# A change to a kernel

A Trainium2 kernel in Tile. Each change is traced through the code before it is run; then its result is given, and at the end why.

## The inputs

From the reference program:

~~~python
kernel_name = 'mk_conv_attn_hybrid_d4_conv_nchw128_9806b4'
~~~

The reference program's inputs, by name, type and shape:

~~~text
x: float32 [4, 128, 64, 64]
L0_conv_w_value: float32 [128, 128]
L0_conv_b_value: float32 [128]
L0_conv_w_off: float32 [128, 256]
L0_conv_b_off: float32 [256]
L0_conv_w_out: float32 [128, 128]
L0_conv_b_out: float32 [128]
L0_conv_bn_gamma: float32 [128]
L0_conv_bn_beta: float32 [128]
L0_conv_bn_mean: float32 [128]
L0_conv_bn_var: float32 [128]
L1_conv_lin1_w: float32 [128, 128]
L1_conv_lin1_b: float32 [128]
L1_conv_dw_w: float32 [128, 1, 3, 3]
L1_conv_dw_b: float32 [128]
L1_conv_fc_in_w: float32 [128, 32]
L1_conv_mam_in_w: float32 [2, 32, 257]
L1_conv_mam_conv_w: float32 [2, 192, 4]
L1_conv_mam_conv_b: float32 [2, 192]
L1_conv_mam_dt_bias: float32 [2, 1]
L1_conv_mam_A_log: float32 [2, 1]
L1_conv_mam_D: float32 [2, 1]
L1_conv_mam_norm_w: float32 [2, 64]
L1_conv_mam_out_w: float32 [2, 64, 32]
L1_conv_fc_out_w: float32 [32, 128]
L1_conv_bn_g: float32 [128]
L1_conv_bn_b: float32 [128]
L1_conv_conv4_w: float32 [128, 128]
L1_conv_conv4_b: float32 [128]
L2_attn_theta_attn: float32 [8]
L2_attn_phi_ffn: float32 [8]
L2_attn_w1: float32 [2048, 8]
L2_attn_b1: float32 [2048]
L2_attn_w2: float32 [128, 2048]
L2_attn_b2: float32 [128]
L2_attn_gamma1: float32 [128]
L2_attn_beta1: float32 [128]
L2_attn_gamma2: float32 [128]
L2_attn_beta2: float32 [128]
L2_ffn_router_w: float32 [128, 8]
L2_ffn_router_b: float32 [8]
L2_ffn_expert_w: float32 [8, 128, 128]
L2_ffn_expert_b: float32 [8, 128]
L3_attn_W1: float32 [256, 16]
L3_attn_b1: float32 [16]
L3_attn_w2: float32 [16, 1]
L3_attn_b2: float32 [1]
L3_ffn_router_w: float32 [128, 8]
L3_ffn_router_b: float32 [8]
L3_ffn_expert_w: float32 [8, 128, 128]
L3_ffn_expert_b: float32 [8, 128]
~~~

## The kernel

This version passes the check below. Parts that the changes do not touch are left out, as marked.

~~~python
from contextlib import ExitStack
import concourse.bass as bass
import concourse.tile as tile
from concourse import mybir
from concourse.masks import make_identity
from concourse._compat import with_exitstack
F32 = mybir.dt.float32
I32 = mybir.dt.int32
AF = mybir.ActivationFunctionType
ALU = mybir.AluOpType
AX = mybir.AxisListType
PSUM = bass.MemoryType.PSUM
DRAM = bass.MemoryType.DRAM
P = 128
NB = 4
HW = 64
L = HW * HW
NT = L // P
# ... lines 19 to 23 left out
NE = 8
# ... lines 25 to 45 left out
    at, out = 0, {}
# ... lines 47 to 64 left out
class Kernel:
    def __init__(self, ctx, tc, ins, out):
        self.tc, self.nc, self.ins, self.out = tc, tc.nc, ins, out
        nc = self.nc
        self.const = ctx.enter_context(tc.tile_pool(name="const", bufs=1))
        self.X = self.const.tile([P, NB * L], F32, name="X")
# ... lines 71 to 78 left out
        self.eps5 = self.const.tile([P, 1], F32, name="eps5")
# ... lines 80 to 86 left out
    def load(self, pool, name, shape, view=None, eng=None):
# ... lines 88 to 90 left out
    def layer0(self):
        tc, nc, X = self.tc, self.nc, self.X
# ... lines 93 to 96 left out
        TG = 4
# ... lines 98 to 102 left out
        with ExitStack() as outer:
            fp = outer.enter_context(tc.tile_pool(name="d0x", bufs=1))
            over = fp.tile([1, 1], I32, name="over")
            with ExitStack() as ctx:
                cp = ctx.enter_context(tc.tile_pool(name="d0c", bufs=1))
                sm = ctx.enter_context(tc.tile_pool(name="d0s", bufs=3))
                vp = ctx.enter_context(tc.tile_pool(name="d0v", bufs=1))
                wp = ctx.enter_context(tc.tile_pool(name="d0w", bufs=1))
                qp = ctx.enter_context(tc.tile_pool(name="d0q", bufs=2))
# ... lines 112 to 130 left out
                for dst, src, st in ((w, w_off, 32), (brow, self.row("b_off"), 27)):
                    d5 = dst[:, P:].rearrange("p (a x y g) -> p a x y g", a=3, x=3, y=3)
                    s3 = src.rearrange("p (g j) -> p j g", j=st)
                    for a in range(3):
                        for kx in range(3):
                            j0, step = (2 * kx + a, 6) if a < 2 else (18 + kx, 3)
# ... lines 137 to 211 left out
                    rstd = sm.tile([P, 1], F32, name="rstd", bufs=1)
# ... lines 213 to 236 left out
                def tents(om, m, r):
                    D = 2 * r + 1
                    o = om[:, 0:18 * m]
                    tent = wp.tile([P, D, 18 * m], F32, name=f"tent{r}", tag="tent")
                    ab = wp.tile([P, 18 * m], F32, name=f"ab{r}", tag="t0")
                    for d in range(-r, r + 1):
                        if abs(d) == r:
                            k = R2 + r - 1
                            nc.scalar.activation(tent[:, d + r, :], o, AF.Relu, bias=shift[:, k:k + 1],
                                                 scale=float(d // r))
                        else:
                            nc.scalar.activation(ab, o, AF.Abs, bias=shift[:, d + R2:d + R2 + 1])
                            nc.scalar.activation(tent[:, d + r, :], ab, AF.Relu, bias=self.ones[:, 0:1],
                                                 scale=-1.0)
                    return tent
                def weights(om, tent, wt, m, r):
                    D = 2 * r + 1
# ... lines 254 to 257 left out
                    C = 3 * m
                    Q = wp.tile([P, D, N, C], F32, name=f"Q{r}", tag="Q")
                    def product(out, kx, d0, d1):
                        sh = [P, D, d1 - d0, C]
# ... lines 262 to 269 left out
                    t0 = wp.tile([P, D, D, C], F32, name=f"t0{r}", tag="t0")
                    product(t0, 1, 0, D)
                    add(Q[:, :, 1:D + 1, :], Q[:, :, 1:D + 1, :], t0)
                    t1 = wp.tile([P, D, D - 2, C], F32, name=f"t1{r}", tag="t0")
# ... lines 274 to 420 left out
                def multiply(i, s):
                    pr = qp.tile([P, W, TG * P], F32, name="pr")
# ... lines 423 to 437 left out
                def cast(i):
                    at_ = wp.tile([P, TG * P], F32, name="at_")
                    for k in range(TG):
                        ks = slice(k * P, (k + 1) * P)
                        nc.scalar.activation(at_[:, ks], sums[i][:, ks], AF.Copy,
                                             scale=fine[:, i * TG + k:i * TG + k + 1])
# ... lines 444 to 578 left out
    def layer0_gather(self):
        tc, nc, X = self.tc, self.nc, self.X
# ... lines 581 to 584 left out
        with ExitStack() as ctx:
            cp = ctx.enter_context(tc.tile_pool(name="l0c", bufs=1))
            sm = ctx.enter_context(tc.tile_pool(name="l0s", bufs=2))
            qp = ctx.enter_context(tc.tile_pool(name="l0q", bufs=3))
# ... lines 589 to 660 left out
                rstd = sm.tile([P, 1], F32, name="rstd")
# ... lines 662 to 762 left out
    def layer1(self, after):
        tc, X = self.tc, self.X
# ... lines 765 to 767 left out
        GS = NT // NG
        dram = after.enter_context(tc.tile_pool(name="l1d", bufs=1, space=DRAM))
        ga = after.enter_context(tc.tile_pool(name="l1a", bufs=1))
        with ExitStack() as ctx:
            cp = ctx.enter_context(tc.tile_pool(name="l1c", bufs=1))
            sp = ctx.enter_context(tc.tile_pool(name="l1s", bufs=2))
# ... lines 774 to 813 left out
            sh = [P, GS, 2]
# ... lines 815 to 986 left out
            def skips(g):
                q = groups[g]
                xv = q.tm[:, :, 0:128].rearrange("p j (d e) -> p j d e", d=2)
                for dr in range(2):
                    nc.scalar.activation(xv[:, :, dr, :], xv[:, :, dr, :], AF.Copy,
                                         scale=self.row("D")[:, dr:dr + 1])
# ... lines 993 to 1051 left out
            def behind(n, p):
# ... lines 1053 to 1067 left out
                for k in range(2):
# ... lines 1069 to 1071 left out
                    yss.append(ys)
                yield
                turned = []
                for k in range(2):
# ... lines 1076 to 1081 left out
                    turned.append(yT)
                    yield
                for k in range(2):
# ... lines 1085 to 1087 left out
                    nc.vector.bn_stats(bst[:, NG * n + ks[k], :], ps)
# ... lines 1089 to 1096 left out
            for G in range(-AHEAD, N + 1):
# ... lines 1098 to 1105 left out
                if G >= 1 and i >= NG // 2:
                    backs.append(behind(n, NG - 1 - i))
# ... lines 1108 to 1110 left out
                for j in range(GS):
                    if now is not None and j == 0:
# ... lines 1113 to 1123 left out
                    if last is not None and j == 0:
# ... lines 1125 to 1154 left out
                    if now is not None and not product:
# ... lines 1156 to 1159 left out
                    if nxt is not None and j == 1:
                        lines(*nxt)
                    if last is not None and j == 2:
# ... lines 1163 to 1165 left out
                    for b in list(backs):
                        if next(b, b) is b:
# ... lines 1168 to 1176 left out
            nc.scalar.activation(sc, mv[:, 1:2], AF.Sqrt, bias=self.eps5)
            nc.vector.reciprocal(sc, sc)
# ... lines 1179 to 1186 left out
    def ln_stats(self, pool, t, g, tag=""):
        nc = self.nc
        st = pool.tile([P, g, 6], F32, name="ln_st")
        for k in range(g):
            nc.vector.bn_stats(st[:, k, :], t[:, k, :])
        mean = pool.tile([P, g], F32, name=f"ln_mean{tag}")
        rstd = pool.tile([P, g], F32, name=f"ln_rstd{tag}")
        d = pool.tile([P, g], F32, name="ln_d")
        nc.vector.tensor_add(mean, st[:, :, 1], st[:, :, 4])
        nc.vector.tensor_scalar(mean, mean, 0.5, None, ALU.mult)
# ... lines 1197 to 1200 left out
        nc.scalar.activation(rstd, rstd, AF.Sqrt, bias=self.eps5, scale=1.0 / P)
        nc.vector.reciprocal(rstd, rstd)
        return mean, rstd
    def ln(self, pool, dst, t, g):
        mean, rstd = self.ln_stats(pool, t, g)
        for k in range(g):
            self.nc.vector.tensor_scalar(dst[:, k, :], t[:, k, :], mean[:, k:k + 1], rstd[:, k:k + 1],
                                         ALU.subtract, ALU.mult)
    def ln_scalar(self, pool, dst, t, g):
        nc = self.nc
        mean, rstd = self.ln_stats(pool, t, g)
        nmr = pool.tile([P, g], F32, name="ln_nmr")
        nc.vector.scalar_tensor_tensor(nmr, mean, -1.0, rstd, ALU.mult, ALU.mult)
        for k in range(g):
            nc.scalar.activation(dst[:, k, :], t[:, k, :], AF.Identity, bias=nmr[:, k:k + 1],
                                 scale=rstd[:, k:k + 1])
    def cos(self, pool, dst, src, shape, name):
        nc = self.nc
        k = pool.tile(shape, F32, name=f"{name}_k")
# ... lines 1220 to 1224 left out
        nc.scalar.activation(dst, dst, AF.Sin, bias=self.halfpi, scale=-1.0)
    def layer2(self):
        tc = self.tc
        nc = self.nc
        GT, NG = 8, NB * NT // 8
        T = self.X.rearrange("p (t c) -> p t c", c=P)
        with ExitStack() as ctx:
            cp = ctx.enter_context(tc.tile_pool(name="l2c", bufs=1))
            ap = ctx.enter_context(tc.tile_pool(name="l2a", bufs=2))
            sm = ctx.enter_context(tc.tile_pool(name="l2s", bufs=2))
            hp = ctx.enter_context(tc.tile_pool(name="l2h", bufs=12))
            pq = ctx.enter_context(tc.tile_pool(name="l2pq", bufs=1, space=PSUM))
            ph = ctx.enter_context(tc.tile_pool(name="l2ph", bufs=4, space=PSUM))
            pf = ctx.enter_context(tc.tile_pool(name="l2pf", bufs=2, space=PSUM))
            pt = ctx.enter_context(tc.tile_pool(name="l2pt", bufs=1, space=PSUM))
# ... lines 1240 to 1256 left out
            def stream(g):
                return T[:, g * GT:(g + 1) * GT, :]
# ... lines 1259 to 1261 left out
            def gate(k):
                if k < NK_:
# ... lines 1264 to 1269 left out
                    S.activation(x, ps, AF.Sigmoid, bias=gate_b)
                    V.scalar_tensor_tensor(self.X[:, ks], x, 1.0, self.X[:, ks], ALU.add, ALU.mult)
                if k >= 2:
                    ps = ph.tile([P, 512], F32, name="psf", tag="phh")
                    for v in range(4):
                        c = (k - 2) * 512 + v * P
                        nc.tensor.transpose(ps[:, v * P:(v + 1) * P], self.X[:, c:c + P], self.ident)
                    S.copy(self.X[:, (k - 2) * 512:(k - 1) * 512], ps)
            st = {}
            def moments(name, g, t, lo, hi):
                if lo == 0:
                    st[name, g] = sm.tile([P, GT, 6], F32, name=f"st{name}")
                for k in range(lo, hi):
                    V.bn_stats(st[name, g][:, k, :], t[:, k, :])
            def variance(name, g):
                s = st[name, g]
                mean = sm.tile([P, GT], F32, name=f"mean{name}")
                rstd = sm.tile([P, GT], F32, name=f"rstd{name}")
                d = sm.tile([P, GT], F32, name=f"d{name}")
                V.tensor_add(mean, s[:, :, 1], s[:, :, 4])
                V.tensor_scalar(mean, mean, 0.5, None, ALU.mult)
# ... lines 1291 to 1294 left out
                st[name, g] = mean, rstd
            def root(name, g):
                rstd = st[name, g][1]
                S.activation(rstd, rstd, AF.Sqrt, bias=self.eps5, scale=1.0 / P)
            def mapped(name, g, dst, t):
                mean, rstd = st.pop((name, g))
                V.reciprocal(rstd, rstd)
                for k in range(GT):
                    V.tensor_scalar(dst[:, k, :], t[:, k, :], mean[:, k:k + 1], rstd[:, k:k + 1],
# ... lines 1304 to 1309 left out
            def cosine(x):
                S.activation(x, x, AF.Abs)
                S.activation(x, x, AF.Sin, bias=self.halfpi, scale=-1.0)
# ... lines 1313 to 1357 left out
            def fed(g, h):
                st["ff", g, h] = hp.tile([P, 512], F32, name="ff", bufs=2)
                S.activation(st["ff", g, h], st.pop(("pff", g, h)), AF.Identity, bias=self.col("ffn_b2"))
# ... lines 1361 to 1368 left out
            def d_ready(g):
                mean, rstd = st["D", g]
                V.reciprocal(rstd, rstd)
                V.scalar_tensor_tensor(mean, mean, -1.0, rstd, ALU.mult, ALU.mult)
            def d_norm(g, h):
# ... lines 1374 to 1376 left out
                for k in range(4 * h, 4 * h + 4):
                    S.activation(st["u2", g][:, k, :], st["x1", g][:, k, :], AF.Identity, bias=nmr[:, k:k + 1],
                                 scale=rstd[:, k:k + 1])
# ... lines 1380 to 1385 left out
            def hidden(g, h, m):
                phs = []
                for k in range(NK):
# ... lines 1389 to 1391 left out
                    phs.append(phh)
                return phs
            def rectify(g, h, m, phs, on_vector):
                hids = []
                for k in range(NK):
# ... lines 1397 to 1400 left out
                    else:
                        S.activation(hid, phs[k], AF.Relu, bias=b1[:, f:f + 1])
                    hids.append(hid)
# ... lines 1404 to 1411 left out
            def on(g, step, *args):
                if 0 <= g < NG:
                    step(*([g] + list(args)))
            GATES, LAST_GATES = (0, 1, 1, 1, 2, 2, 2, 2), (0, 1, 1, 1, 2, 2, 1, 0)
            ON_VECTOR = ((0, 1, 3), (1,), (1,), (1, 3), (1,), (1,), (1, 3), (1,))
            def slot(p, s):
# ... lines 1418 to 1424 left out
                if phs is not None:
# ... lines 1426 to 1432 left out
                if s == 0:
                    on(a, lambda g: moments("A", g, stream(g), 0, GT))
# ... lines 1435 to 1441 left out
                elif s == 2:
                    on(d, lambda g: moments("D", g, st["x1", g], 4, GT))
                    on(d, lambda g: variance("D", g))
                    on(b, lambda g: moments("B", g, st["u", g], 0, 4))
                elif s == 3:
                    on(b, lambda g: moments("B", g, st["u", g], 4, GT))
                    on(b, lambda g: variance("B", g))
                    for name, g in (("D", d), ("A", a), ("B", b)):
                        on(g, lambda g: root(name, g))
# ... lines 1451 to 1457 left out
                elif s == 6:
# ... lines 1459 to 1461 left out
                    on(p, lambda g: moments("D", g, st["x1", g], 0, 4))
# ... lines 1463 to 1466 left out
            for _ in range(4):
                gate(next(steps))
            for p in range(-3, NG + 1):
                for s in range(8):
                    slot(p, s)
                    for _ in range(GATES[s] if p < -1 else LAST_GATES[s] if p < 0 else 0):
                        gate(next(steps))
    def moe_load(self, ctx, layer):
        cp = ctx.enter_context(self.tc.tile_pool(name=f"m{layer}w", bufs=1, side="right" if layer == 2 else None))
        rw = self.load(cp, f"router_w{layer}", [P, NE], eng=self.nc.sync)
        ew = self.load(cp, f"expert_w{layer}", [P, NE * P], eng=self.nc.sync)
        self.moe_maps[layer] = rw, ew
    def moe_prepare(self, ctx, layer):
        tc, nc = self.tc, self.nc
        LAST = P - 1
        rw, ew = self.moe_maps[layer]
        cp = ctx.enter_context(tc.tile_pool(name=f"m{layer}r", bufs=1))
        rws = cp.tile([P, 4, P], F32, name="rws")
        self.moe_maps[layer] = ew, rws
        with tc.tile_pool(name=f"m{layer}i", bufs=1) as ip, \
                tc.tile_pool(name=f"m{layer}j", bufs=1, space=PSUM) as pp:
            last = ip.tile([P, P], F32, name="last")
            nc.vector.tensor_copy(last, self.ident[:, LAST:P].to_broadcast([P, P]))
            ps = pp.tile([P, NE * P], F32, name="pse")
            for h in range(2):
                nc.tensor.matmul(ps[:, 512 * h:512 * (h + 1)], last, ew[:, 512 * h:512 * (h + 1)],
                                 start=True, stop=True)
            nc.vector.tensor_sub(ew, ew, ps)
            ps = pp.tile([P, NE], F32, name="psw")
            nc.tensor.matmul(ps, last, rw, start=True, stop=True)
            nc.vector.tensor_sub(rw, rw, ps)
            nc.sync.dma_start(ew[LAST:P, :], self.ins[f"expert_b{layer}"].rearrange("e c -> (e c)").unsqueeze(0))
            nc.sync.dma_start(rw[LAST:P, :], self.ins["rows"][ROW[f"router_b{layer}"]].unsqueeze(0))
            nc.vector.memset(rws, 0.0)
            for j in range(4):
                nc.vector.tensor_copy(rws[:, j, 32 * j:32 * j + NE], rw)
    def moe(self, layer):
        tc = self.tc
        SIZES = [8, 8] + [16] * 7
        T = self.X.rearrange("p (t c) -> p t c", c=P)
        LAST = P - 1
        with ExitStack() as ctx:
            cp = ctx.enter_context(tc.tile_pool(name=f"m{layer}c", bufs=1))
            sm = ctx.enter_context(tc.tile_pool(name=f"m{layer}s", bufs=2))
            vp = ctx.enter_context(tc.tile_pool(name=f"m{layer}v", bufs=3))
# ... lines 1512 to 1518 stand in the diff
            vs = [cp.tile([P, 16, P], F32, name=f"v{i}") for i in range(2)]
            for v in vs:
                nc.gpsimd.memset(v[:, :, LAST:P], 1.0)
            ri = cp.tile([P, NE], I32, name="ri")
            rank = cp.tile([P, NE], F32, name="rank")
            nc.gpsimd.iota(ri, pattern=[[-1, NE]], base=NE, channel_multiplier=0)
            nc.vector.tensor_copy(rank, ri)
            first = [sum(SIZES[:i]) for i in range(len(SIZES))]
# ... lines 1527 to 1549 stand in the diff
                n, t0 = SIZES[i], first[i]
                nmr, rstd = st.pop(("norm", i))
                v = vs[i % 2]
                vT = vp.tile([P, 16, P], F32, name="vT")
                psl = pl.tile([P, 512], F32, name="psl")
                def product(h):
                    nc.tensor.matmul(psl, rws[:, h, :], vT[:, 4 * h:4 * h + 4, :].rearrange("p t c -> p (t c)"),
                                     start=h == 0, stop=h == n // 4 - 1)
                for h in range(n // 4):
                    for k in range(4 * h, 4 * h + 4):
                        nc.scalar.activation(v[:, k, 0:LAST], T[:, t0 + k, 0:LAST], AF.Identity,
                                             bias=nmr[:, k:k + 1], scale=rstd[:, k:k + 1])
                        if k % 2:
                            yield
                    if h:
                        product(h - 1)
                    ps = pv.tile([P, 512], F32, name="psv", tag="psv")
                    for k in range(4):
                        nc.tensor.transpose(ps[:, k * P:(k + 1) * P], v[:, 4 * h + k, :], self.ident)
                    nc.scalar.copy(vT[:, 4 * h:4 * h + 4, :].rearrange("p t c -> p (t c)"), ps)
                yield
                product(n // 4 - 1)
                lT = sm.tile([P, 512], F32, name="lT")
                nc.scalar.copy(lT, psl)
                st["logits", i] = vT, lT
                yield
            def gates(i):
                n = SIZES[i]
                vT, lT = st.pop(("logits", i))
                ps = pv.tile([P, 4, 4, 32], F32, name="psg", tag="psv")
                for k in range(4):
                    nc.tensor.transpose(ps[:, k].rearrange("p j e -> p (j e)"), lT[:, k * P:(k + 1) * P], self.ident)
                quads = [P, n // 4, 4, NE]
                sh = [P, n, NE]
# ... lines 1584 to 1623 stand in the diff
                vT, gate = st["gates", i]
                t0 = first[i] + 2 * s
                x = xp.tile([P, 2, NE, P], F32, name="x")
# ... lines 1627 to 1645 stand in the diff
                nc.gpsimd.tensor_tensor(T[:, t0:t0 + 2, :], T[:, t0:t0 + 2, :], x[:, :, 0, :], ALU.add)
            def flip(q):
                ps = pv.tile([P, 512], F32, name="psf", tag="psv")
                for k in range(4):
                    nc.tensor.transpose(ps[:, k * P:(k + 1) * P], T[:, 4 * q + k, :], self.ident)
                o = xp.tile([P, 512], F32, name="o")
                nc.scalar.copy(o, ps)
                n, q = divmod(q, L // 512)
                nc.sync.dma_start(self.out[n][:, q * 512:(q + 1) * 512], o)
            N = len(SIZES)
            pairs = 0
            for p in range(-3, N):
# ... lines 1658 to 1664 stand in the diff
                        experts(p, s)
                        pairs += 1
                        if layer == 3 and pairs % 2 == 0 and pairs >= 6:
                            flip(pairs // 2 - 3)
                    for a in beside:
                        while a[2] < -(-a[1] * (s + 1) // slots):
                            next(a[0])
                            a[2] += 1
                for a in beside:
                    assert next(a[0], None) is None and a[2] == a[1]
            if layer == 3:
                for q in range(pairs // 2 - 2, pairs // 2):
                    flip(q)
    def attention_maps(self, ctx):
        tc, nc = self.tc, self.nc
        LAST = P - 1
        cp = ctx.enter_context(tc.tile_pool(name="r3k", bufs=1))
        with tc.tile_pool(name="r3a", bufs=2, space=PSUM) as aux, tc.tile_pool(name="r3w", bufs=1) as wp:
# ... lines 1683 to 1750 left out
            nc.scalar.activation(tiny, sb, AF.Exp, scale=-1.0)
            nc.vector.tensor_scalar(tiny, tiny, 1e-10, None, ALU.mult)
        self.att_maps = keep, wf, wg, cw, sb, sw, tiny
    def attention(self):
        tc, nc = self.tc, self.nc
        T = self.X.rearrange("p (t c) -> p t c", c=P)
        LAST = P - 1
        LIMIT = 4.0e8
        with ExitStack() as outer:
            dram = outer.enter_context(tc.tile_pool(name="a3d", bufs=1, space=DRAM))
            fp = outer.enter_context(tc.tile_pool(name="a3x", bufs=1))
            kept = dram.tile([P, NB * L], F32, name="kept")
            for n in range(NB):
                nc.sync.dma_start(kept[:, n * L:(n + 1) * L], self.X[:, n * L:(n + 1) * L])
            over = fp.tile([1, 1], I32, name="over")
            with ExitStack() as ctx:
                cp = ctx.enter_context(tc.tile_pool(name="r3c", bufs=1))
                pp = ctx.enter_context(tc.tile_pool(name="r3p", bufs=1, space=PSUM))
                D = pp.tile([P, 4, 512], F32, name="D")
# ... lines 1770 to 1773 left out
                def held_to(op, true, false):
                    for a in true:
                        tc.add_manual_dep(op.ins, a.ins.name, ENDED, reason="same bank")
                    for a in false:
                        if all(a is not b for b in true):
                            tc.declare_no_dep(op.ins, a.ins, reason="other banks")
                def some(*ops):
                    return [a for a in ops if a is not None]
                def first_set(op, side, operands):
                    own = side or any(a is wrote[0] for a in operands)
                    held_to(op, some(logs[side]) + (uses if own else []), some(logs[2]) + uses)
                def other_sets(op, operands):
                    own = any(a is wrote[0] for a in operands)
# ... lines 1787 to 1790 left out
                bp = ctx.enter_context(tc.tile_pool(name="r3b", bufs=1))
                sp = ctx.enter_context(tc.tile_pool(name="r3t", bufs=1))
                sm = ctx.enter_context(tc.tile_pool(name="r3s", bufs=2))
                rp = ctx.enter_context(tc.tile_pool(name="r3r", bufs=1))
# ... lines 1795 to 1802 left out
                def statistics(t0):
                    st = sp.tile([P, 8, 6], F32, name="st")
                    for h in range(2):
                        for k in range(4 * h, 4 * h + 4):
                            nc.vector.bn_stats(st[:, k, :], T[:, t0 + k, :])
                        yield
                    mean = sp.tile([P, 8], F32, name="mean")
                    rstd = sp.tile([P, 8], F32, name="rstd")
                    d = sp.tile([P, 8], F32, name="d")
                    nc.vector.tensor_add(mean, st[:, :, 1], st[:, :, 4])
                    nc.vector.tensor_scalar(mean, mean, 0.5, None, ALU.mult)
# ... lines 1814 to 1817 left out
                    nc.scalar.activation(rstd, rstd, AF.Ln, bias=self.eps5, scale=1.0 / P)
                    nc.scalar.activation(rstd, rstd, AF.Exp, scale=-0.5)
                    norm[0] = mean, rstd
                    yield
                def prepare(n, q):
# ... lines 1823 to 1825 left out
                    mean, rstd = norm[0]
                    for k in range(4):
                        t = n * NT + 4 * q + k
                        nc.vector.tensor_scalar(v[:, k, 0:LAST], T[:, t, 0:LAST], mean[:, t % 8:t % 8 + 1],
# ... lines 1830 to 1834 left out
                    vT = rp.tile([P, 512], F32, name="vT", bufs=1)
                    uses[:] = [nc.vector.tensor_copy(vT, pd)]
# ... lines 1837 to 1839 left out
                    for k, (to, m) in enumerate((("F", wf[0]), ("F", wf[1]), ("G", wg[0]), ("G", wg[1]))):
                        ps = aux()
                        aside(nc.tensor.matmul(ps, m, vT, start=True, stop=True))
                        t = bp.tile([P, 512], F32, name=f"{to}{k % 2}" + (f"_{q}" if to == "G" else ""),
                                    bufs=1 if to == "G" else 3)
                        uses[:] = [nc.scalar.activation(t, ps, AF.Exp, scale=2.0)]
                        wrote[0] = t
                        out[to].append(t)
                        yield
                        nc.vector.tensor_reduce(top[:, 8 * n + q, k:k + 1], t, AX.X, ALU.max)
# ... lines 1850 to 1859 left out
                def products(block, side, again, before, summed):
                    den = num = None
                    now, new = spaces.pop(0), rp.tile([P, 4, 512], F32, name="r", bufs=RB)
                    spaces.append(new)
                    if block is not None:
                        n, ib, parts, end = block
                        cs = slice(parts[0][2].start, 512)
                        dv = D[:, side:side + 3, :]
                        den = n, ib, parts, D[:, 3 * side, :], [D[:, k, :] for k in (1, 2)]
                    if before is not None:
# ... lines 1870 to 1873 left out
                    def product(x, out, row, half, start=True, stop=True):
                        rows = slice(row, row + 32)
                        f = pieces[x[0], x[1]]["F"][half]
                        for k, (t, i, c) in enumerate(x[2]):
# ... lines 1878 to 1880 left out
                            if x is den and row < 64:
                                first_set(op, side, [f, g])
                            elif x is den:
                                other_sets(op, [f, g])
                    def first(x, half):
                        if x is not None:
                            product(x, x[3], 0 if x is den else 32, half, start=half == 0, stop=half == 1)
                    def others(x):
                        if x is not None:
                            for k in range(2):
                                product(x, x[4][k], 64 + 32 * k, 0 if x is den else 1)
# ... lines 1892 to 1903 left out
                    if den is not None:
                        logs[side] = logs[2] = nc.scalar.activation(now[:, 0:3, cs], dv[:, :, cs], AF.Ln)
                        held = n, ib, parts, end, cs, side, now
                    ready_e = None
                    if summed is not None:
                        n1_, ib1, parts1, end1, cs1 = summed
                        ready_e = n1_, ib1, parts1, end1, now[:, 3, :]
                    if den is not None and summed is not None and cs == cs1 == slice(0, 512):
                        nc.scalar.activation(now, now, AF.Exp, scale=-1.0)
                    else:
                        if den is not None:
                            nc.scalar.activation(now[:, 0:3, cs], now[:, 0:3, cs], AF.Exp, scale=-1.0)
                        if summed is not None:
                            nc.scalar.activation(now[:, 3, cs1], now[:, 3, cs1], AF.Exp, scale=-1.0)
                    if num is not None:
# ... lines 1919 to 1925 left out
                    if ready_e is not None:
# ... lines 1927 to 1933 left out
                def weigh(n, ib, parts, end, e):
                    if parts[0][0] == 0:
                        acc[0] = pp.tile([P, 512], F32, name="acc")
                    a = acc[0]
                    for t, i, c in parts:
# ... lines 1939 to 1953 left out
                def ratio(n, ib, z):
                    den = sm.tile([P, 4], F32, name="den")
                    nc.vector.tensor_scalar(den, z[:, :, LAST], tiny, None, ALU.add)
                    nc.vector.reciprocal(den, den)
                    zl = sm.tile([P, 4], F32, name="zl")
                    nc.vector.tensor_reduce(zl, z[:, :, 0:LAST], AX.X, ALU.add)
                    nc.vector.tensor_mul(zl, zl, den)
                    return n, ib, z, den, zl
                def onto(n, ib, z, den, zl):
                    t0 = n * NT + 4 * ib
                    for s in range(4):
                        tt = T[:, t0 + s, 0:LAST]
                        nc.vector.scalar_tensor_tensor(tt, z[:, s, 0:LAST], den[:, s:s + 1], tt, ALU.mult, ALU.add)
                    tl = T[:, t0:t0 + 4, LAST]
# ... lines 1968 to 1979 left out
                def step(block, parts=()):
                    taken = held[SETTLES] is not None or any(1 <= p <= 5 for p in parts)
                    side = int(last[0] == 0 and not taken and not last[1])
                    again = side == last[0]
                    last[:] = side, taken
                    new_held, new_sum, new = products(block, side, again, waiting.pop(), sums.pop())
                    waiting.insert(0, new_held)
                    sums.insert(0, new_sum)
                    for k in range(len(later)):
                        new, held[k] = (later[k](*held[k]) if held[k] is not None else None), new
                    for _ in parts:
                        next(ahead)
                for k, (n, ib) in enumerate(order):
# ... lines 1993 to 1998 left out
                    for r, parts in enumerate(todo):
                        now = ()
                        if ahead is not None and r >= first:
                            now = range(done, done - (done - PARTS) // (rounds - r))
                            done = now.stop
                        step((n, ib, parts, r == rounds - 1), now)
                for k in range(LAG):
                    step(None)
                nc = self.nc
                m = cp.tile([P, 1], F32, name="m")
                nc.vector.tensor_reduce(m, top.rearrange("p a b -> p (a b)"), AX.X, ALU.max)
# ... lines 2010 to 2012 left out
                nc.vector.tensor_reduce(mm, ps[0:1, 0:P], AX.X, ALU.max)
# ... lines 2014 to 2021 left out
            with tc.If(flag > 0):
                for n in range(NB):
                    nc.sync.dma_start(self.X[:, n * L:(n + 1) * L], kept[:, n * L:(n + 1) * L])
                self.attention_tanh()
    def attention_tanh(self):
        tc, nc = self.tc, self.nc
        T = self.X.rearrange("p (t c) -> p t c", c=P)
        with ExitStack() as ctx:
            cp = ctx.enter_context(tc.tile_pool(name="a3c", bufs=1))
            bp = ctx.enter_context(tc.tile_pool(name="a3b", bufs=1))
            sm = ctx.enter_context(tc.tile_pool(name="a3s", bufs=2))
            hp = ctx.enter_context(tc.tile_pool(name="a3h", bufs=6))
            ep = ctx.enter_context(tc.tile_pool(name="a3e", bufs=3))
            pm = ctx.enter_context(tc.tile_pool(name="a3pm", bufs=1, space=PSUM))
            ps_ = ctx.enter_context(tc.tile_pool(name="a3ps", bufs=3, space=PSUM))
            po = ctx.enter_context(tc.tile_pool(name="a3po", bufs=1, space=PSUM))
# ... lines 2038 to 2044 left out
            for n in range(NB):
                tn = T[:, n * NT:(n + 1) * NT, :]
                v1 = bp.tile([P, NT, P + 1], F32, name="v1")
                nc.gpsimd.memset(v1[:, :, P:P + 1], 1.0)
                vT = bp.tile([P, L], F32, name="vT")
# ... lines 2050 to 2052 left out
                for q in range(8):
# ... lines 2054 to 2056 left out
                    nc.scalar.copy(vT[:, q * 512:(q + 1) * 512], ps)
                fr = bp.tile([P, L], F32, name="fr")
                for q in range(8):
                    ps = pm.tile([P, 512], F32, name="psx", tag="psx")
                    nc.tensor.matmul(ps, w1f, vT[:, q * 512:(q + 1) * 512], start=True, stop=True)
# ... lines 2062 to 2064 left out
                vT8 = vT.rearrange("p (m j) -> p j m", j=8)
# ... lines 2066 to 2068 left out
                for ib in range(8):
# ... lines 2070 to 2075 left out
                    for jt in range(4 * ib + 4):
# ... lines 2077 to 2079 left out
                        for r in range(4):
                            for c in range(4):
                                m = 16 * jt + 4 * c + r
                                th = hp.tile([P, 512], F32, name="th")
                                nc.scalar.activation(th[:, cs], fr[:, ib * 512 + lo * P:(ib + 1) * 512],
                                                     AF.Tanh, bias=gb[:, m:m + 1])
                                nc.tensor.matmul(sc[32 * c:32 * c + 32, cs], w2z[:, 24 - 8 * r:56 - 8 * r],
                                                 th[:, cs], start=(r == 0), stop=(r == 3))
                        if held is not None:
                            weigh(*held)
                        e = ep.tile([P, 512], F32, name="e")
                        nc.scalar.activation(e[:, cs], sc[:, cs], AF.Exp, bias=self.row("att_b2"))
# ... lines 2092 to 2096 left out
                    for s in range(4):
                        den = sm.tile([P, 1], F32, name="den")
                        nc.vector.tensor_scalar(den, acc[s][:, P:P + 1], 1e-10, None, ALU.add)
                        nc.vector.reciprocal(den, den)
                        tt = tn[:, 4 * ib + s, :]
                        nc.vector.scalar_tensor_tensor(tt, acc[s][:, 0:P], den, tt, ALU.mult, ALU.add)
@with_exitstack
def tile_conv_attn_hybrid(ctx: ExitStack, tc: tile.TileContext, ins: dict, out: bass.AP):
    k = Kernel(ctx, tc, ins, out)
    k.layer0()
    k.moe_maps = {}
    two = ExitStack()
    with ExitStack() as gate:
        k.layer1(gate)
        k.moe_load(two, 2)
        k.layer2()
    k.attention_maps(ctx)
    k.moe_load(ctx, 3)
# ... lines 2115 to 2122 stand in the diff
        return np.asarray(i[name])
    def columns(parts):
        return np.concatenate([np.reshape(a, (P, -1)) for a in parts], axis=1)
    cb = f("L1_conv_mam_conv_b")
    a = {"x": f("x").reshape(NB, P, L)}
    a["cols"] = columns([
        f("L0_conv_bn_gamma"), f("L0_conv_bn_beta"), f("L0_conv_bn_mean"), f("L0_conv_bn_var"),
        f("L0_conv_b_out"), f("L1_conv_lin1_b"), f("L1_conv_dw_w"), f("L1_conv_dw_b"),
        f("L1_conv_bn_g"), f("L1_conv_bn_b"), f("L1_conv_conv4_b"), f("L1_conv_mam_norm_w"),
        cb[:, 64:128].reshape(P), cb[:, 128:192].reshape(P),
        f("L2_attn_b1").reshape(NFC, P).T, f("L2_attn_b2"), np.tile(f("L3_attn_b1"), 8),
    ])
    tm = np.zeros((2, 192), np.float32)
    tm[:, 0:128] = cb[:, 0:128]
    a["rows"] = np.concatenate([np.reshape(r, -1) for r in (
        f("L0_conv_b_value"), f("L0_conv_b_off").reshape(G, 32)[:, :27], tm,
# ... lines 2139 to 2145 left out
    a["out_wT"] = f("L1_conv_mam_out_w").reshape(P, 32).T
# ... lines 2147 to 2158 left out
    a["ffn_w1T"] = f("L2_attn_w1").T
    a["ffn_w2T"] = f("L2_attn_w2").T.reshape(NFC, P, P).transpose(1, 0, 2)
    for n in (2, 3):
        a[f"router_w{n}"] = f(f"L{n}_ffn_router_w")
        a[f"expert_w{n}"] = f(f"L{n}_ffn_expert_w").transpose(1, 0, 2).reshape(P, NE * P)
# ... lines 2164 to 2173 left out
def kernel(**inputs):
# ... lines 2175 to 2179 left out
    for name, a in _lay_out(_np, inputs).items():
        arrays[f"in_{name}_dram"] = a
        ins[name] = nc.dram_tensor(f"in_{name}_dram", a.shape, mybir.dt.from_np(a.dtype), kind="ExternalInput").ap()
# ... lines 2183 to 2187 left out
~~~

## The check

Each version is built for the chip and then run in the instruction-level simulator with its race detector on. The run must end, and the outputs must be finite and agree with the reference within bounds. A version can fail by a data race, a semaphore race, a deadlock, NaN or inf, wrong values, a read of memory that it has not written, or a refusal by the build. The simulator fills memory that was never written with NaN and refuses most reads of bytes that still belong to an earlier tile. Tile gives a tile its slot at its first write; tiles of one tag take their slots in the order in which the code first writes them, while other ready work may be reordered; a deadlock over slots is found when the kernel is built.

## Change 1, to the kernel above

~~~diff
--- before.py
+++ after.py
@@ -1512,7 +1512,12 @@
             xp = ctx.enter_context(tc.tile_pool(name=f"m{layer}x", bufs=3))
             pv = ctx.enter_context(tc.tile_pool(name=f"m{layer}pv", bufs=1, space=PSUM))
             pl = ctx.enter_context(tc.tile_pool(name=f"m{layer}pl", bufs=1, space=PSUM))
-            pe = ctx.enter_context(tc.tile_pool(name=f"m{layer}pe", bufs=3, space=PSUM))
+            pe = ctx.enter_context(tc.tile_pool(name=f"m{layer}pe", bufs=5, space=PSUM))
+            pw = ctx.enter_context(tc.tile_pool(name=f"m{layer}pw", bufs=1, space=PSUM))
+            w = pw.tile([P, 512], F32, name="w")
+            work = {"bs": w[:, 0:96].rearrange("p (t s) -> p t s", s=6), "d": w[:, 96:112], "root": w[:, 112:128],
+                    "m": w[:, 128:144], "pr": w[:, 256:384].rearrange("p (t e) -> p t e", e=NE),
+                    "one": w[:, 384:512].rearrange("p (t e) -> p t e", e=NE)}
             nc = InOrder(tc)
             ew, rws = self.moe_maps[layer]
             tc.keep_in_program_order(self.nc.scalar.preload_act_table_set("natural_log_exp_and_others"))
@@ -1527,23 +1532,26 @@
             st = {}
             def moments(i):
                 n, t0 = SIZES[i], first[i]
-                bs = sm.tile([P, n, 6], F32, name=f"bs{n}")
-                for k in range(0, n, 2):
-                    for j in (k, k + 1):
-                        nc.vector.bn_stats(bs[:, j, :], T[:, t0 + j, :])
-                    yield
+                bs, d, root = (work[name][:, 0:n] for name in ("bs", "d", "root"))
+                for k in range(n):
+                    nc.vector.bn_stats(bs[:, k, :], T[:, t0 + k, :])
+                    if k % 4 == 3:
+                        yield
                 mean = sm.tile([P, n], F32, name=f"mean{n}")
                 rstd = sm.tile([P, n], F32, name=f"rstd{n}")
-                d = sm.tile([P, n], F32, name=f"d{n}")
-                nc.vector.tensor_sub(d, bs[:, :, 1], bs[:, :, 4])
-                nc.vector.tensor_mul(d, d, d)
-                nc.vector.tensor_add(rstd, bs[:, :, 2], bs[:, :, 5])
-                nc.vector.scalar_tensor_tensor(rstd, d, 32.0, rstd, ALU.mult, ALU.add)
+                odd = sm.tile([P, n, 2], F32, name=f"odd{n}")
+                nc.vector.tensor_copy(odd, bs[:, :, 4:6])
+                nc.vector.tensor_sub(d, bs[:, :, 1], odd[:, :, 0])
+                nc.vector.tensor_copy(rstd, d)
+                nc.vector.scalar_tensor_tensor(root, d, 32.0, rstd, ALU.mult, ALU.mult)
+                nc.vector.tensor_add(rstd, bs[:, :, 2], odd[:, :, 1])
+                nc.vector.tensor_add(rstd, root, rstd)
+                nc.vector.tensor_add(d, bs[:, :, 1], odd[:, :, 0])
+                yield
                 nc.scalar.activation(rstd, rstd, AF.Ln, bias=self.eps5, scale=1.0 / P)
                 nc.scalar.activation(rstd, rstd, AF.Exp, scale=-0.5)
                 yield
-                nc.vector.tensor_add(mean, bs[:, :, 1], bs[:, :, 4])
-                nc.vector.scalar_tensor_tensor(mean, mean, -0.5, rstd, ALU.mult, ALU.mult)
+                nc.vector.scalar_tensor_tensor(mean, d, -0.5, rstd, ALU.mult, ALU.mult)
                 st["norm", i] = mean, rstd
                 yield
             def logits(i):
@@ -1584,40 +1592,41 @@
                 psl = ps[:, :, 0:n // 4, 0:NE].rearrange("p k j e -> p j k e")
                 def across(x):
                     return x.unsqueeze(2).to_broadcast(sh)
-                pr = sm.tile(sh, F32, name=f"pr{n}")
+                yield
+                pr, one = (work[name][:, 0:n] for name in ("pr", "one"))
+                both = sm.tile(sh, F32, name=f"both{n}")
+                gate = sm.tile(sh, F32, name=f"gate{n}")
                 m = sm.tile([P, n], F32, name=f"m{n}")
                 mq = m.rearrange("p (j k) -> p j k", k=4)
                 nc.vector.tensor_reduce(mq, psl, AX.X, ALU.max)
-                nc.vector.tensor_tensor(pr.rearrange("p (j k) e -> p j k e", k=4), psl,
+                nc.vector.tensor_tensor(both.rearrange("p (j k) e -> p j k e", k=4), psl,
                                         mq.unsqueeze(3).to_broadcast(quads), ALU.subtract)
-                nc.scalar.activation(pr, pr, AF.Exp)
                 yield
-                nc.vector.tensor_reduce(m, pr, AX.X, ALU.add)
-                nc.vector.reciprocal(m, m)
-                nc.vector.tensor_tensor(pr, pr, across(m), ALU.mult)
+                nc.scalar.activation(both, both, AF.Exp)
                 yield
-                gate = sm.tile(sh, F32, name=f"gate{n}")
-                one = sm.tile(sh, F32, name=f"one{n}")
-                mx = sm.tile([P, 2, n], F32, name=f"mx{n}")
+                nc.vector.tensor_reduce(m, both, AX.X, ALU.add)
+                nc.vector.reciprocal(work["m"][:, 0:n], m)
+                nc.vector.tensor_tensor(pr, both, across(work["m"][:, 0:n]), ALU.mult)
+                mx = sm.tile([P, n, 2], F32, name=f"mx{n}")
                 rk = sm.tile([P, n], F32, name=f"rk{n}")
                 for k in range(2):
-                    nc.vector.tensor_reduce(mx[:, k, :], pr, AX.X, ALU.max)
-                    nc.vector.tensor_tensor(one, pr, across(mx[:, k, :]), ALU.is_equal)
+                    nc.vector.tensor_reduce(mx[:, :, k], pr, AX.X, ALU.max)
+                    yield
+                    nc.vector.tensor_tensor(one, pr, across(mx[:, :, k]), ALU.is_equal)
                     nc.vector.tensor_tensor(one, one, rank.unsqueeze(1).to_broadcast(sh), ALU.mult)
-                    yield
                     nc.vector.tensor_reduce(rk, one, AX.X, ALU.max)
                     nc.vector.tensor_tensor(one, one, across(rk), ALU.is_equal)
                     yield
                     if k == 0:
-                        nc.vector.scalar_tensor_tensor(pr, one, -2.0, pr, ALU.mult, ALU.add)
-                        nc.vector.tensor_tensor(gate, one, across(mx[:, 0, :]), ALU.mult)
+                        nc.vector.tensor_scalar(gate, one, -2.0, None, ALU.mult)
+                        nc.vector.tensor_add(pr, pr, gate)
+                        nc.vector.tensor_tensor(both, one, across(mx[:, :, 0]), ALU.mult)
                     else:
-                        nc.vector.tensor_tensor(one, one, across(mx[:, 1, :]), ALU.mult)
-                        nc.vector.tensor_add(gate, gate, one)
-                    yield
-                nc.vector.tensor_add(m, mx[:, 0, :], mx[:, 1, :])
+                        nc.vector.tensor_tensor(one, one, across(mx[:, :, 1]), ALU.mult)
+                        nc.vector.tensor_add(one, one, both)
+                nc.vector.tensor_reduce(m, mx, AX.X, ALU.add)
                 nc.vector.reciprocal(m, m)
-                nc.vector.tensor_tensor(gate, gate, across(m), ALU.mult)
+                nc.vector.tensor_tensor(gate, one, across(m), ALU.mult)
                 st["gates", i] = vT, gate
                 yield
             def experts(i, s):
@@ -1627,19 +1636,19 @@
                 at_once = s % 2 == 0
                 for u in range(2):
                     k = 2 * s + u
-                    pex = pe.tile([P, NE, P], F32, name="pex")
+                    pex = [pe.tile([P, 4, P], F32, name="pex") for h in range(2)]
                     for h in range(2):
-                        nc.tensor.matmul(pex[:, 4 * h:4 * h + 4, :], vT[:, k, :],
-                                         ew[:, 512 * h:512 * (h + 1)], start=True, stop=True)
-                    for e in range(4):
-                        nc.scalar.activation(x[:, u, e, :], pex[:, e, :], AF.Identity, scale=gate[:, k, e:e + 1])
+                        nc.tensor.matmul(pex[h], vT[:, k, :], ew[:, 512 * h:512 * (h + 1)], start=True, stop=True)
+                    for e in range(3):
+                        nc.scalar.activation(x[:, u, e, :], pex[0][:, e, :], AF.Identity, scale=gate[:, k, e:e + 1])
+                    nc.vector.tensor_scalar(x[:, u, 3, :], pex[0][:, 3, :], gate[:, k, 3:4], None, ALU.mult)
                     if at_once:
                         for e in range(4):
-                            nc.vector.scalar_tensor_tensor(x[:, u, e, :], pex[:, 4 + e, :],
+                            nc.vector.scalar_tensor_tensor(x[:, u, e, :], pex[1][:, e, :],
                                                            gate[:, k, 4 + e:5 + e], x[:, u, e, :],
                                                            ALU.mult, ALU.add)
                     else:
-                        nc.vector.tensor_tensor(x[:, u, 4:NE, :], pex[:, 4:NE, :],
+                        nc.vector.tensor_tensor(x[:, u, 4:NE, :], pex[1],
                                                 gate[:, k, 4:NE].unsqueeze(2).to_broadcast([P, 4, P]), ALU.mult)
                 for w in (2, 1) if at_once else (4, 2, 1):
                     nc.gpsimd.tensor_tensor(x[:, :, 0:w, :], x[:, :, 0:w, :], x[:, :, w:2 * w, :], ALU.add)
@@ -1658,7 +1667,8 @@
                 beside = []
                 for step, i in ((gates, p + 1), (logits, p + 2), (moments, p + 3)):
                     if 0 <= i < N:
-                        beside.append([step(i), 9 if step is gates else SIZES[i] // 2 + 2, 0])
+                        parts = {gates: 8, logits: SIZES[i] // 2 + 2, moments: SIZES[i] // 4 + 3}[step]
+                        beside.append([step(i), parts, 0])
                 slots = SIZES[p] // 2 if p >= 0 else 12
                 for s in range(slots):
                     if p >= 0:
@@ -2115,8 +2125,8 @@
     with two:
         k.moe_prepare(two, 2)
         k.moe(2)
+    k.moe_prepare(ctx, 3)
     k.attention()
-    k.moe_prepare(ctx, 3)
     k.moe(3)
 def _lay_out(np, i):
     def f(name):
~~~

### Trace

1. The diff in order:
   - Pools: `pe` goes from 3 two-bank tiles to `bufs=5` one-bank tiles. New pool `pw` holds one PSUM tile `w` [P,512], cut into `bs`, `d`, `root`, `m`, `pr`, `one`.
   - `moments`: statistics go to `w`; new SBUF tile `odd`; yields every 4 tokens.
   - `gates`: a yield after the `psg` transposes; `both` is new; `pr`, `one` and the reciprocal live in `w`; `mx` becomes [P,n,2].
   - `experts`: `pex` becomes two [P,4,P] tiles; VectorE takes e=3.
   - Driver: gates 8 parts, moments `SIZES[i] // 4 + 3`.
   - Top level: `moe_prepare(ctx, 3)` moves before `attention()`.

2. PSUM banks. Before: `pv` 1, `pl` 1, `pe` 3 × (8·128·4 = 4096 bytes, 2 banks) = 6, total 8. After: 1 + 1 + 5·1 + 1 = 8. A `pex` tile is 4·128·4 = 2048 bytes, exactly one bank, so each matmul stays inside one.

3. Slices of `w`: `bs` 0:96 (16·6), `d` 96:112, `root` 112:128, `m` 128:144, `pr` 256:384 (16·8), `one` 384:512. None overlap. Columns 144:256 are never written and never read. For n = 8, `[:, 0:n]` takes the first 8 tokens of each view, for writer and reader alike.

4. Does any VectorE instruction read two PSUM tensors? The Trainium skill's PSUM page says the second would come back as zeros. In `moments`: `tensor_copy(odd, bs[:, :, 4:6])` has one; `tensor_sub(d, bs.., odd..)` one; `scalar_tensor_tensor(root, d, 32.0, rstd` reads `d` in PSUM and `rstd` in SBUF; `tensor_add(rstd, root, rstd)` one; the sum into `d` one; the final `mean` reads `d` with SBUF `rstd`. In `gates`: `psl` pairs with SBUF `mq`; `pr` is made from SBUF `both` and PSUM `m`; `one` pairs with `mx`, `rank`, `rk`, `both` or `m`, all SBUF; `tensor_add(pr, pr, gate)` has SBUF `gate`. The `-2.0` step was split precisely along this line. All outputs in PSUM are F32, the 4-byte width VectorE must write there. GpSimd is given no `w` operand and no `pex` operand, and ScalarE never touches `w`.

5. Values in `moments`. `odd[:, :, 0]` is field 4 and `odd[:, :, 1]` field 5. `rstd` = d, `root` = 32·d·d, then `rstd` = f2 + f5 + root: the old formula. `d` is then overwritten with f1 + f4 after its last read, and `mean` = -0.5·d·rstd. `d` lives over two yields, but only one `moments` generator is active per p, and `gates` writes other columns.

6. Values in `gates`. Softmax: `both` = exp, `m` its sum, `pr` = both/m. For k=0, `one` is the one-hot, `gate` = -2·one, `pr` gains it, `both` = one·mx0 (the exponentials are dead by then). For k=1, `one` is rebuilt by `is_equal` on `pr`, multiplied by mx1, and `both` is added. `tensor_reduce(m, mx, AX.X, ALU.add)` sums the two maxima of each token. `gate` = one/m. The result matches the old algebra.

7. Generator counts. `gates`: after transposes 1, after subtract 2, after Exp 3, two per k makes 7, end 8. `moments` n=16: 4 + 1 + 1 + 1 = 7 = 16//4+3; n=8: 2+3 = 5. The assertion `a[2] == a[1]` with an exhausted generator holds.

8. The new yield leaves `psg` unread while others run, and `pv` has one slot. Can `logits` take a `psv` tile in between? For p=2, 8 slots: s=0 gives gates 1 part and logits ceil(10/8)=2 parts, activations only; logits transposes in its third part, in s=1, after gates part 2 has read `psg`. For p=0 with 4 slots: gates takes 2 parts in s=0, then logits 3. For p=-1 with 12: gates reads at s=1, logits(1) reaches part 3 at s=4. `logits` always comes after the reads.

9. `flip` also uses tag `psv`, and runs before the beside work. In layer 3, p=1 s=1 has `pairs` = 6, but gates(2) had 2 parts in s=0. At p=2 s=1, `pairs` = 10, so `flip(2)` is written between the `psg` transposes (s=0) and the `psg` reads (later in s=1). Is this a cycle? The TensorE transposes of `psf` wait for release of `psg`, which needs two VectorE reads. Those need the already issued transposes, earlier VectorE work on `pex` matmuls that stand before the flip on TensorE, and slots for `both16` and `m16`, whose tiles from two groups back are finished with. ScalarE's `copy(o, ps)` stalls behind the flip, but nothing VectorE must do before the reads comes from it. With order kept per engine, the wait graph is acyclic; the same shape recurs at p=3 to 7. `InOrder` is not printed; an order imposed across all engines would turn this into a deadlock, so a residual risk stays.

10. `pex`: with 5 slots and 2 per u, each pair is drained by instructions following its own matmuls, so a slot always frees. `pex[0]` is now read by ScalarE (e 0..2) and VectorE (e=3) in one bank and quadrant, a pairing the skill's PSUM page calls a collision. Both reads are of one tile, and Tile serializes two engines on one bank within a tensor. `x[:, u, 3, :]` is written before the at-once accumulation and before the GpSimd sums read it. `for w in (2, 1)` is local to `experts`, and `work` already holds its views, so the outer `w` is not harmed.

11. Moved `moe_prepare`. It reads `self.ident`, the `m3w` tiles and inputs, all present since `k.moe_load(ctx, 3)`. `k.moe(3)` finds `ew, rws` as before. Its 3 PSUM banks and `last` are freed before attention. `rws`, 4·128·4 = 2048 bytes per partition, now stays through `attention()`. Some lines of the attention pools are left out, so that total cannot be formed. Inside `moe`, SBUF shrinks, as `bs`, `d`, `pr` and `one` leave and `odd` and `both` arrive.

12. Weighing: no certain fault is met. The riskiest new access is the `psg` read after `flip`'s `psf` claim; it is closed by the VectorE reads depending only on transposes issued a slot earlier. Lesser doubts are unseen `InOrder` and 2 KiB more in attention. The forecast is that the version passes.

Verdict before the run: it passes the check (chance of passing: 77 in 100).

### Result

The version passed the check.

## Why change 1 passed

A near version was refused by the build:

~~~text
AssertionError: tensor_tensor: in0 and in1 cannot both be in PSUM; an instruction reads at most one non-scalar input from PSUM (copy one to SBUF first)
  line 2121, in tile_conv_attn_hybrid: k.moe(2)
  line 1675, in moe: next(a[0])
  line 1541, in moments: nc.vector.tensor_sub(d, bs[:, :, 1], bs[:, :, 4])
  line 61, in <lambda>: return lambda *args, **kwargs: self.tc.keep_in_program_order(op(*args, **kwargs))
~~~

From that version to this one (the hunks that bear on the fault; one other is left out):

~~~diff
--- before.py
+++ after.py
@@ -1515,7 +1515,8 @@
             pe = ctx.enter_context(tc.tile_pool(name=f"m{layer}pe", bufs=5, space=PSUM))
             pw = ctx.enter_context(tc.tile_pool(name=f"m{layer}pw", bufs=1, space=PSUM))
-            work = {name: pw.tile(shape, F32, name=name) for name, shape in (
-                ("bs", [P, 16, 6]), ("d", [P, 16]), ("rstd", [P, 16]), ("pr", [P, 16, NE]),
-                ("one", [P, 16, NE]), ("both", [P, 16, NE]))}
+            w = pw.tile([P, 512], F32, name="w")
+            work = {"bs": w[:, 0:96].rearrange("p (t s) -> p t s", s=6), "d": w[:, 96:112], "root": w[:, 112:128],
+                    "m": w[:, 128:144], "pr": w[:, 256:384].rearrange("p (t e) -> p t e", e=NE),
+                    "one": w[:, 384:512].rearrange("p (t e) -> p t e", e=NE)}
             nc = InOrder(tc)
             ew, rws = self.moe_maps[layer]
@@ -1539,12 +1540,15 @@
                 mean = sm.tile([P, n], F32, name=f"mean{n}")
                 rstd = sm.tile([P, n], F32, name=f"rstd{n}")
-                nc.vector.tensor_sub(d, bs[:, :, 1], bs[:, :, 4])
-                nc.vector.tensor_mul(d, d, d)
-                nc.vector.tensor_add(root, bs[:, :, 2], bs[:, :, 5])
-                nc.vector.scalar_tensor_tensor(root, d, 32.0, root, ALU.mult, ALU.add)
-                nc.vector.tensor_add(d, bs[:, :, 1], bs[:, :, 4])
+                odd = sm.tile([P, n, 2], F32, name=f"odd{n}")
+                nc.vector.tensor_copy(odd, bs[:, :, 4:6])
+                nc.vector.tensor_sub(d, bs[:, :, 1], odd[:, :, 0])
+                nc.vector.tensor_copy(rstd, d)
+                nc.vector.scalar_tensor_tensor(root, d, 32.0, rstd, ALU.mult, ALU.mult)
+                nc.vector.tensor_add(rstd, bs[:, :, 2], odd[:, :, 1])
+                nc.vector.tensor_add(rstd, root, rstd)
+                nc.vector.tensor_add(d, bs[:, :, 1], odd[:, :, 0])
                 yield
-                nc.scalar.activation(root, root, AF.Ln, bias=self.eps5, scale=1.0 / P)
-                nc.scalar.activation(rstd, root, AF.Exp, scale=-0.5)
+                nc.scalar.activation(rstd, rstd, AF.Ln, bias=self.eps5, scale=1.0 / P)
+                nc.scalar.activation(rstd, rstd, AF.Exp, scale=-0.5)
                 yield
                 nc.vector.scalar_tensor_tensor(mean, d, -0.5, rstd, ALU.mult, ALU.mult)
@@ -1590,22 +1594,24 @@
                     return x.unsqueeze(2).to_broadcast(sh)
                 yield
-                pr, one, both = (work[name][:, 0:n] for name in ("pr", "one", "both"))
+                pr, one = (work[name][:, 0:n] for name in ("pr", "one"))
+                both = sm.tile(sh, F32, name=f"both{n}")
+                gate = sm.tile(sh, F32, name=f"gate{n}")
                 m = sm.tile([P, n], F32, name=f"m{n}")
                 mq = m.rearrange("p (j k) -> p j k", k=4)
                 nc.vector.tensor_reduce(mq, psl, AX.X, ALU.max)
-                nc.vector.tensor_tensor(pr.rearrange("p (j k) e -> p j k e", k=4), psl,
+                nc.vector.tensor_tensor(both.rearrange("p (j k) e -> p j k e", k=4), psl,
                                         mq.unsqueeze(3).to_broadcast(quads), ALU.subtract)
                 yield
-                nc.scalar.activation(pr, pr, AF.Exp)
+                nc.scalar.activation(both, both, AF.Exp)
                 yield
-                nc.vector.tensor_reduce(m, pr, AX.X, ALU.add)
-                nc.vector.reciprocal(m, m)
-                nc.vector.tensor_tensor(pr, pr, across(m), ALU.mult)
-                mx = sm.tile([P, 2, n], F32, name=f"mx{n}")
+                nc.vector.tensor_reduce(m, both, AX.X, ALU.add)
+                nc.vector.reciprocal(work["m"][:, 0:n], m)
+                nc.vector.tensor_tensor(pr, both, across(work["m"][:, 0:n]), ALU.mult)
+                mx = sm.tile([P, n, 2], F32, name=f"mx{n}")
                 rk = sm.tile([P, n], F32, name=f"rk{n}")
                 for k in range(2):
-                    nc.vector.tensor_reduce(mx[:, k, :], pr, AX.X, ALU.max)
+                    nc.vector.tensor_reduce(mx[:, :, k], pr, AX.X, ALU.max)
                     yield
-                    nc.vector.tensor_tensor(one, pr, across(mx[:, k, :]), ALU.is_equal)
+                    nc.vector.tensor_tensor(one, pr, across(mx[:, :, k]), ALU.is_equal)
                     nc.vector.tensor_tensor(one, one, rank.unsqueeze(1).to_broadcast(sh), ALU.mult)
                     nc.vector.tensor_reduce(rk, one, AX.X, ALU.max)
@@ -1613,13 +1619,13 @@
                     yield
                     if k == 0:
-                        nc.vector.scalar_tensor_tensor(pr, one, -2.0, pr, ALU.mult, ALU.add)
-                        nc.vector.tensor_tensor(both, one, across(mx[:, 0, :]), ALU.mult)
+                        nc.vector.tensor_scalar(gate, one, -2.0, None, ALU.mult)
+                        nc.vector.tensor_add(pr, pr, gate)
+                        nc.vector.tensor_tensor(both, one, across(mx[:, :, 0]), ALU.mult)
                     else:
-                        nc.vector.tensor_tensor(one, one, across(mx[:, 1, :]), ALU.mult)
-                        nc.vector.tensor_add(both, both, one)
-                gate = sm.tile(sh, F32, name=f"gate{n}")
-                nc.vector.tensor_add(m, mx[:, 0, :], mx[:, 1, :])
+                        nc.vector.tensor_tensor(one, one, across(mx[:, :, 1]), ALU.mult)
+                        nc.vector.tensor_add(one, one, both)
+                nc.vector.tensor_reduce(m, mx, AX.X, ALU.add)
                 nc.vector.reciprocal(m, m)
-                nc.vector.tensor_tensor(gate, both, across(m), ALU.mult)
+                nc.vector.tensor_tensor(gate, one, across(m), ALU.mult)
                 st["gates", i] = vT, gate
                 yield
~~~

The place most likely to break is the statistics and gating work that moved into the PSUM tile `w`. The rule, given by both the near version's message and the Trainium skill's PSUM page, is that a VectorE instruction takes at most one non-scalar tensor input from PSUM. The page adds that on the chip a second one reads as zeros.

The near version wrote `nc.vector.tensor_sub(d, bs[:, :, 1], bs[:, :, 4])` with both inputs in `bs`, and the build stopped there. This version first runs `nc.vector.tensor_copy(odd, bs[:, :, 4:6])` into SBUF, then subtracts `odd[:, :, 0]`. The copy `nc.vector.tensor_copy(rstd, d)` does the same for the square. In `gates`, `both` moves to SBUF, and `nc.vector.tensor_scalar(gate, one, -2.0, None, ALU.mult)` followed by `tensor_add(pr, pr, gate)` replaces the form that read `one` and `pr` together.

The near version's `pw` also held six separately named tiles. Padded to one bank each they need 6, and with 5 + 1 + 1 that is 13 of 8 banks. That limit was not reached in its run (not run). Here one `w` of 2048 bytes gives 1 + 1 + 5 + 1 = 8.

The trace in hindsight. The forecast was right. Step 4 decided it by finding at most one PSUM tensor input in each changed VectorE instruction; step 2 closes the bank total at 8.

Step 12 is false in "depending only on transposes issued a slot earlier": the `psg` reads also stand behind earlier VectorE expert work, hence its `pex` matmuls, and need slots for `m16` and `both16`, as step 9 itself lists.

The result settles, for the check, step 9's doubt about the unprinted `InOrder`: `flip` between the `psg` transposes and reads did not deadlock. It also settles step 11's open total, the 2048 bytes of `rws` held through `attention()`. Both rested on left-out lines.

To carry over. When VectorE scratch moves from SBUF to PSUM, list the tensor inputs of each instruction that touches it and confirm that at most one is in PSUM; then count banks per tag, `bufs` times those of its largest tile, since each tile is padded to whole banks.
